# A change to a kernel

A Trainium2 kernel in Tile for eight cores. Each change is traced through the code before it is run; then its result is given, and at the end why.

## The reference

~~~python
import numpy as np
import jax
import jax.numpy as jnp
def _softmax(x, axis=-1):
    return jax.nn.softmax(x, axis=axis)
def _gelu(x):
    return jax.nn.gelu(x, approximate=True)
def _silu(x):
    return jax.nn.silu(x)
def _sigmoid(x):
    return jax.nn.sigmoid(x)
def _layernorm(x, axis=-1, eps=1e-05):
    m = jnp.mean(x, axis=axis, keepdims=True)
    v = jnp.var(x, axis=axis, keepdims=True)
    return (x - m) / jnp.sqrt(v + eps)
def _scatter_add(tgt, idx, src, axis=0):
    return tgt.at[idx].add(src)
def _segment_sum(src, seg, n):
    return jax.ops.segment_sum(src, seg, n)
kernel_name = 'mk_adaln_d1_jaxref_r4_f0587b'
def setup_float32(seed: int=0):
    np.random.seed(seed)
    _w = jnp.asarray
    def _L0_attn_setup():
        import jax, jax.numpy as jnp
        import numpy as np
        B, S, E, H, P = (2, 512, 256, 16, 512)
        HD = E // H
        key = jax.random.key(0)
        ks = jax.random.split(key, 10)
        std = E ** (-0.5)
        x = jax.random.normal(ks[0], (B, S, E), jnp.float32)
        Wq = jax.random.normal(ks[1], (E, E), jnp.float32) * std
        Wk = jax.random.normal(ks[2], (E, E), jnp.float32) * std
        Wv = jax.random.normal(ks[3], (E, E), jnp.float32) * std
        Wo = jax.random.normal(ks[4], (E, E), jnp.float32) * std
        rel_key = jax.random.normal(ks[5], (P, HD), jnp.float32) * 0.02
        z = jnp.zeros((E,), jnp.float32)
        return {'x': x, 'Wq': Wq, 'bq': z, 'Wk': Wk, 'bk': z, 'Wv': Wv, 'bv': z, 'Wo': Wo, 'bo': z, 'rel_key': rel_key}
    _L0_attn_in = _L0_attn_setup()
    def _L0_ffn_setup():
        import jax, jax.numpy as jnp
        import numpy as np
        B, S, D, O, E, K = (2, 512, 256, 256, 8, 2)
        key = jax.random.key(0)
        ks = jax.random.split(key, 6)
        def w(k, shape, fan_in):
            return jax.random.normal(k, shape, jnp.float32) * fan_in ** (-0.5)
        return {'x': jax.random.normal(ks[0], (B, S, D), jnp.float32), 'gate_w': w(ks[1], (E, D), D), 'gate_b': jnp.zeros((E,), jnp.float32), 'w1': w(ks[2], (E, D, O), D), 'b1': jnp.zeros((E, O), jnp.float32), 'w2': w(ks[3], (E, O, O), O), 'b2': jnp.zeros((E, O), jnp.float32), 'w3': w(ks[4], (E, O, O), O), 'b3': jnp.zeros((E, O), jnp.float32)}
    _L0_ffn_in = _L0_ffn_setup()
    _L0_c = _w((lambda *s: np.random.randn(*s).astype(np.float32) * 0.05)(4, 256))
    _L0_wmod = _w((lambda *s: np.random.randn(*s).astype(np.float32) * 0.05)(256, 6 * 256) * 256 ** (-0.5))
    _d = {'L0_attn_x': _L0_attn_in['x'], 'L0_attn_Wq': _L0_attn_in['Wq'], 'L0_attn_bq': _L0_attn_in['bq'], 'L0_attn_Wk': _L0_attn_in['Wk'], 'L0_attn_bk': _L0_attn_in['bk'], 'L0_attn_Wv': _L0_attn_in['Wv'], 'L0_attn_bv': _L0_attn_in['bv'], 'L0_attn_Wo': _L0_attn_in['Wo'], 'L0_attn_bo': _L0_attn_in['bo'], 'L0_attn_rel_key': _L0_attn_in['rel_key'], 'L0_ffn_gate_w': _L0_ffn_in['gate_w'], 'L0_ffn_gate_b': _L0_ffn_in['gate_b'], 'L0_ffn_w1': _L0_ffn_in['w1'], 'L0_ffn_b1': _L0_ffn_in['b1'], 'L0_ffn_w2': _L0_ffn_in['w2'], 'L0_ffn_b2': _L0_ffn_in['b2'], 'L0_ffn_w3': _L0_ffn_in['w3'], 'L0_ffn_b3': _L0_ffn_in['b3'], 'L0_c': _L0_c, 'L0_wmod': _L0_wmod}
    _x0 = _d['L0_attn_x']
    _d['L0_attn_x'] = jax.random.normal(jax.random.fold_in(jax.random.key(0), 1), (4, 2048, 256), dtype=_x0.dtype)
    del _x0
    return _d
def reference_float32(L0_attn_x, L0_attn_Wq, L0_attn_bq, L0_attn_Wk, L0_attn_bk, L0_attn_Wv, L0_attn_bv, L0_attn_Wo, L0_attn_bo, L0_attn_rel_key, L0_ffn_gate_w, L0_ffn_gate_b, L0_ffn_w1, L0_ffn_b1, L0_ffn_w2, L0_ffn_b2, L0_ffn_w3, L0_ffn_b3, L0_c, L0_wmod):
    def _L0_attn_ref(x, Wq, bq, Wk, bk, Wv, bv, Wo, bo, rel_key):
        import jax, jax.numpy as jnp
        import numpy as np
        B, S, E, H, P = (2, 512, 256, 16, 512)
        HD = E // H
        b, s, e = x.shape
        p, hd = rel_key.shape
        h = e // hd
        scale = hd ** (-0.5)
        def split_heads(t):
            return t.reshape(b, s, h, hd).transpose(0, 2, 1, 3)
        q = split_heads(x @ Wq + bq)
        k = split_heads(x @ Wk + bk)
        v = split_heads(x @ Wv + bv)
        scores = jnp.einsum('bhid,bhjd->bhij', q, k)
        rel = jnp.einsum('bhid,pd->bhip', q, rel_key)
        i = jnp.arange(s)[:, None]
        j = jnp.arange(s)[None, :]
        rel_idx = jnp.clip(j - i + p - 1, 0, p - 1)
        bias = jnp.take_along_axis(rel, jnp.broadcast_to(rel_idx[None, None], (b, h, s, s)), axis=3)
        causal = j <= i
        logits = jnp.where(causal[None, None], (scores + bias) * scale, -jnp.inf)
        attn = jax.nn.softmax(logits, axis=-1)
        out = jnp.einsum('bhij,bhjd->bhid', attn, v)
        out = out.transpose(0, 2, 1, 3).reshape(b, s, e)
        return out @ Wo + bo
    def _L0_ffn_ref(x, gate_w, gate_b, w1, b1, w2, b2, w3, b3):
        import jax, jax.numpy as jnp
        import numpy as np
        B, S, D, O, E, K = (2, 512, 256, 256, 8, 2)
        probs = jax.nn.softmax(x @ gate_w.T + gate_b, axis=-1)
        _, topi = jax.lax.top_k(probs, K)
        onehot = jax.nn.one_hot(topi, E, dtype=probs.dtype)
        cw = jnp.einsum('bske,bsk->bse', onehot, probs[..., :K])
        out = jnp.zeros(x.shape[:2] + (O,), x.dtype)
        for e in range(E):
            h = jax.nn.relu(x @ w1[e] + b1[e])
            h = jax.nn.relu(h @ w2[e] + b2[e])
            h = h @ w3[e] + b3[e]
            out = out + cw[..., e:e + 1] * h
        return out
    x = L0_attn_x
    mod = (_silu(L0_c) @ L0_wmod).reshape(L0_c.shape[0], 6, 1, -1)
    sa, ca, ga, sb, cb, gb = (mod[:, 0], mod[:, 1], mod[:, 2], mod[:, 3], mod[:, 4], mod[:, 5])
    ga = (2 * (ga >= 0) - 1) * jnp.maximum(jnp.abs(ga), 0.25)
    gb = (2 * (gb >= 0) - 1) * jnp.maximum(jnp.abs(gb), 0.25)
    h = _layernorm(x, axis=-1) * (1 + ca) + sa
    x = x + ga * _L0_attn_ref(h, L0_attn_Wq, L0_attn_bq, L0_attn_Wk, L0_attn_bk, L0_attn_Wv, L0_attn_bv, L0_attn_Wo, L0_attn_bo, L0_attn_rel_key)
    h = _layernorm(x, axis=-1) * (1 + cb) + sb
    x = x + gb * _L0_ffn_ref(h, L0_ffn_gate_w, L0_ffn_gate_b, L0_ffn_w1, L0_ffn_b1, L0_ffn_w2, L0_ffn_b2, L0_ffn_w3, L0_ffn_b3)
    return x
_drawn_inputs = setup_float32
def setup_float32(seed=0):
    import zlib
    import numpy as np
    out = dict(_drawn_inputs(seed))
    spreads = {'L0_attn_bq': (0.0, 2.0),
     'L0_attn_bk': (0.0, 2.0),
     'L0_attn_bv': (0.0, 0.305),
     'L0_attn_bo': (0.0, 0.323),
     'L0_ffn_gate_b': (0.0, 0.611),
     'L0_ffn_b1': (0.0, 2.0),
     'L0_ffn_b2': (0.0, 2.0),
     'L0_ffn_b3': (0.0, 0.8)}
    factors = {'L0_attn_rel_key': 53.731, 'L0_ffn_w1': 2.689}
    for name, (base, spread) in spreads.items():
        noise = np.random.default_rng([zlib.crc32(name.encode()), seed]).standard_normal(out[name].shape)
        drawn = base * np.exp(spread * noise) if base else spread * noise
        out[name] = jnp.asarray(drawn.astype(out[name].dtype))
    for name, factor in factors.items():
        out[name] = (out[name] * factor).astype(out[name].dtype)
    return out
def setup_inputs():
    return {k: jnp.asarray(v).astype(jnp.bfloat16) for k, v in setup_float32(0).items()}
def reference(**inputs):
    out = reference_float32(**{k: v.astype(jnp.float32) for k, v in inputs.items()})
    return jax.tree.map(lambda v: v.astype(jnp.bfloat16), out)
~~~

## The kernel

This version passes the check below.

~~~python
from collections import deque
import concourse.bass as bass
import concourse.tile as tile
from concourse import mybir
AF = mybir.ActivationFunctionType
ALU = mybir.AluOpType
BF = mybir.dt.bfloat16
F32 = mybir.dt.float32
U32 = mybir.dt.uint32
I32 = mybir.dt.int32
PSUM = bass.MemoryType.PSUM
NT = 8
EPS = 1e-5
BIG = 3.0e38
def input_shard_spec():
    b = ("core_a", "core_b")
    return {"L0_attn_x": (b, None, None), "L0_c": (b, None)}
def bc(ap, axis, n):
    a = ap.unsqueeze(axis)
    shape = list(a.shape)
    shape[axis] = n
    return a.to_broadcast(shape)
class Sub:
    def __init__(self, ap):
        self.ap = ap
    def __getitem__(self, idx):
        return self.ap if idx == slice(None) else self.ap[idx]
def kernel(tc, ins, outs):
    nc = tc.nc
    V, S, G, PE = nc.vector, nc.scalar, nc.gpsimd, nc.tensor
    x = ins["L0_attn_x"]
    out = outs[0]
    rho_sp = nc.sync.partition_id() % 2
    rho_pool = nc.gpsimd.partition_id() % 2
    rho_dve = nc.vector.partition_id() % 2
    from contextlib import ExitStack
    with ExitStack() as es:
        pool = lambda name, bufs, **k: es.enter_context(tc.tile_pool(name=name, bufs=bufs, **k))
        cst = pool("cst", 1)
        wk = pool("wk", 2)
        pn = pool("pn", 2)
        pf = pool("pf", 24)
        psS = pool("psS", 3, space=PSUM)
        psM = pool("psM", 2, space=PSUM)
        tail = [False]
        def ps(shape, dt=F32, name="m"):
            if tail[0] and name[:2] == "pl":
                a = psS.tile([128, 2, 4, 128], F32, name=name, tag="s")
                n = 1
                for d in shape[1:]:
                    n *= d
                v = a[:, 0].rearrange("p a b -> p (a b)")[:, 0:n]
                if len(shape) == 4:
                    v = v.rearrange("p (a b c) -> p a b c", a=shape[1], b=shape[2])
                return Sub(v)
            return psM.tile(shape, dt, name=name, tag="m")
        ev = [nc.dram_tensor(f"ev{t}", [128, 8, 256], BF) for t in range(NT)]
        qd = [nc.dram_tensor(f"qd{t}", [128, 256], BF) for t in range(NT)]
        cwd = [nc.dram_tensor(f"cwd{t}", [8, 128], BF) for t in range(NT)]
        es.enter_context(tc.manual_schedule(engines={PE.engine, S.engine, G.engine}))
        xn = {}
        def load_x(t):
            a = wk.tile([128, 2, 256], BF, name="xn", tag="xn", bufs=3)
            nc.sync.dma_start(out=a[:], in_=x[0, 256 * t:256 * t + 256, :].rearrange("(b p) f -> p b f", p=128))
            xn[t] = a
        def load(nm, shape, src, pl=cst, eng=nc.sync, **kw):
            a = pl.tile(shape, BF, name=nm, **kw)
            eng.dma_start(out=a[:], in_=src)
            return a
        spm = tc.manual_schedule(engines={nc.sync.engine, V.engine})
        spm.__enter__()
        load_x(0)
        cT = load("cT", [128, 2], ins["L0_c"][0, :].rearrange("(k p) -> p k", p=128), eng=nc.scalar)
        wm_src = ins["L0_wmod"][:, :].rearrange("(k p) o -> p k o", p=128)
        wmc = [load("wmod0", [128, 2, 512], wm_src[:, :, 0:512], pf, nc.scalar, tag="F")]
        rk = ins["L0_attn_rel_key"]
        rkt = load("rkt", [128, 4, 16], rk[:, :].rearrange("(b p) d -> p b d", p=128))
        wsrc = lambda nm: ins["L0_attn_" + nm][:, :].rearrange("(k p) o -> p k o", p=128)
        Wk = load("Wk", [128, 2, 256], wsrc("Wk"))
        Wq = load("Wq", [128, 2, 256], wsrc("Wq"), eng=nc.scalar)
        bqT = load("bqT", [128, 2], ins["L0_attn_bq"][:].rearrange("(j p) -> p j", p=128), eng=nc.scalar)
        load_x(1)
        Wv = load("Wv", [128, 2, 256], wsrc("Wv"))
        NB = 34
        def wmod(k, lo, n):
            assert lo % 512 + n <= 512
            return wmc[lo // 512][:, k, lo % 512:lo % 512 + n]
        L, W = {}, {}
        def bulk_loads():
            stk = L['stk'] = cst.tile([NB, 128], BF, name="stk")
            nc.sync.dma_start(out=stk[0:16, :], in_=ins["L0_ffn_b1"][:, :].rearrange("e (k p) -> (e k) p", p=128))
            nc.sync.dma_start(out=stk[16:32, :], in_=ins["L0_ffn_b2"][:, :].rearrange("e (k p) -> (e k) p", p=128))
            nc.sync.dma_start(out=stk[32:34, :], in_=ins["L0_attn_bv"][:].rearrange("(k p) -> k p", p=128))
            for i in (1, 2):
                wmc.append(load(f"wmod{i}", [128, 2, 512], wm_src[:, :, 512 * i:512 * i + 512], pf, tag="F"))
            Wo = L['Wo'] = load("Wo", [128, 2, 256], wsrc("Wo"))
            bo = L['bo'] = load("bo", [128, 256], ins["L0_attn_bo"][None, :].to_broadcast([128, 256]))
            xo = L['xo'] = cst.tile([128, NT, 256], BF, name="xo")
            nc.sync.dma_start(
                out=xo[:].unsqueeze(2),
                in_=x[0].rearrange("(t n two) f -> n t two f", two=2, t=NT)[:, :, bass.ds(rho_sp, 1), :])
            load_x(2)
            gw = L['gw'] = load("gw", [8, 256], ins["L0_ffn_gate_w"][:, :])
            gb8 = L['gb8'] = load("gb8", [128, 8], ins["L0_ffn_gate_b"][None, :].to_broadcast([128, 8]))
            for i in (1, 2, 3):
                W[i] = cst.tile([128, 8, 2, 256], BF, name=f"w{i}")
                for e in range(0, 8, 2):
                    nc.sync.dma_start(out=W[i][:, e:e + 2],
                                      in_=ins[f"L0_ffn_w{i}"][e:e + 2].rearrange("e (k p) o -> p e k o", p=128))
            b3 = L['b3'] = load("b3", [8, 256], ins["L0_ffn_b3"][:, :])
        idf = cst.tile([128, 128], F32, name="idf")
        V.memset(idf[:], 1.0)
        G.affine_select(out=idf[:], in_=idf[:], pattern=[[-1, 128]], compare_op=ALU.is_equal, fill=0.0,
                        base=0, channel_multiplier=1)
        idb = cst.tile([128, 128], BF, name="idb")
        G.tensor_copy(idb[:], idf[:])
        mhalf = cst.tile([128, 2], F32, name="mhalf")
        V.memset(mhalf[:], -0.5)
        idf1 = cst.tile([128, 1], F32, name="idf1")
        V.memset(idf1[:], 1.0)
        RTp = cst.tile([128, 832], BF, name="RTp")
        V.memset(RTp[:], 0.0)
        V.memset(RTp[:, bass.ds(160 + rho_dve, 1)], 0.0)
        sel8 = cst.tile([128, 8, 8, 16], BF, name="sel8")
        ii = cst.tile([128, 1], I32, name="ii")
        G.iota(ii[:], pattern=[[0, 1]], base=0, channel_multiplier=1)
        i4 = cst.tile([128, 16, 8], I32, name="i4")
        G.iota(i4[:], pattern=[[0, 16], [1, 8]], base=0, channel_multiplier=0)
        G.tensor_copy(sel8[:], bc(idb[:].rearrange("p (i d) -> p i d", d=16), 2, 8))
        def late_early():
            W0 = cst.tile([128, 130], F32, name="W0")
            G.memset(W0[:], 1.0)
            G.affine_select(out=W0[:], in_=W0[:], pattern=[[1, 130]], compare_op=ALU.is_ge, fill=0.0,
                            base=0, channel_multiplier=-1)
            G.tensor_copy(msk[:], W0[:, bass.ds(rho_pool, 64, 2)])
            for b0, b1 in ((0, 2), (2, 16)):
                G.memset(Vh[:, b0:b1, :, 16:17], 1.0)
                G.memset(Vh[:, b0:b1, 16, 0:16], 0.0)
            G.iota(iota8[:], pattern=[[1, 8]], base=0, channel_multiplier=0, allow_small_or_imprecise_dtypes=True)
        msk = cst.tile([128, 64], BF, name="msk")
        Kt = cst.tile([128, 2, 2048], BF, name="Kt")
        Vt = cst.tile([128, 16, 17 * 17], BF, name="Vt")
        Vh = Vt[:].rearrange("p b (h d) -> p b h d", d=17)
        iota8 = cst.tile([128, 8], F32, name="iota8")
        silb = cst.tile([128, 2], BF, name="silb")
        mA = cst.tile([128, 4], F32, name="mA")
        T = cst.tile([128, 768], BF, name="T")
        QZ, B8 = {}, {}
        def modmm(p, lo, n):
            for m in range(n):
                for k in range(2):
                    PE.matmul(p[:, m:m + 1], wmod(k, lo + 128 * m, 128), silb[:, k:k + 1],
                              start=(k == 0), stop=(k == 1))
        def ln(srcs, dst, t0=False):
            nb = len(srcs)
            mv = wk.tile([128, nb, 2], F32, name="mv", tag="mv", bufs=3)
            for b in range(nb):
                st = wk.tile([128, 6], F32, name="st", tag="st", bufs=4)
                V.bn_stats(st[:], srcs[b])
                V.bn_aggr(mv[:, b, :], st[:])
            ve = wk.tile([128, nb], F32, name="ve", tag="ve", bufs=3)
            rs = wk.tile([128, nb], F32, name="rs", tag="rs", bufs=3)
            G.tensor_scalar(ve[:], mv[:, :, 1], EPS, None, ALU.add)
            G.tensor_tensor(rs[:], ve[:], mhalf[:, 0:nb], ALU.pow)
            def fin():
                for b in range(nb):
                    V.tensor_scalar(dst[b], srcs[b], mv[:, b, 0:1], rs[:, b:b + 1], ALU.subtract, ALU.mult)
            return fin
        def make_qz(t, Q):
            QZ[t] = wk.tile([128, 2, 2, 128], BF, name="QZ", tag="QZ")
            for c in range(2):
                V.tensor_scalar(QZ[t][:, c], Q[:], par[:, c:c + 1], None, ALU.mult)
        def load_b8(t):
            B8[t] = wk.tile([128, 4, 2, 2, 128], BF, name="B8", tag="B8")
            for c in range(8):
                nc.sync.dma_start(out=B8[t][16 * c:16 * c + 16].rearrange("p r c j n -> p (r c) (j n)"),
                                  in_=qd[t][:, :].rearrange("(h d) x -> d h x", d=16))
        def mask_b8(t):
            v = B8[t][:].rearrange("p r c j n -> p (r c j) n")
            for i in range(2):
                V.tensor_tensor(v[:, 8 * i:8 * i + 8], v[:, 8 * i:8 * i + 8], bc(mask8[:], 1, 8), ALU.mult)
        def proj_tasks(t):
            st = {}
            early = t < 3
            def a():
                if t + 2 < NT and t > 0:
                    load_x(t + 2)
                xh = wk.tile([128, 2, 256], BF, name="xh", tag="xh")
                st["fin"] = ln([xn[t][:, b, :] for b in range(2)], [xh[:, b, :] for b in range(2)])
                st["xh"] = xh
            def a2():
                st["fin"]()
            def b():
                xh = st["xh"]
                p = ps([128, 2, 2, 128], BF, name="pxT")
                for k in range(2):
                    for b in range(2):
                        PE.transpose(p[:, k, b, :], xh[:, b, 128 * k:128 * k + 128], idb[:])
                hT = wk.tile([128, 2, 256], BF, name="hT", tag="hT")
                for k in range(2):
                    src = p[:, k].rearrange("p b n -> p (b n)")
                    if early and k == 1:
                        S.activation(hT[:, k, :], src, AF.Identity, bias=mA[:, k:k + 1], scale=mA[:, 2 + k:3 + k])
                    else:
                        V.tensor_scalar(hT[:, k, :], src, mA[:, 2 + k:3 + k], mA[:, k:k + 1], ALU.mult, ALU.add)
                hq = wk.tile([128, 2, 128], BF, name="hq", tag="hq")
                V.tensor_copy(hq[:], hT[:, :, bass.ds(rho_dve, 128, 2)])
                st["hT"], st["hq"] = hT, hq
            def kk():
                hT = st["hT"]
                p = ps([128, 2, 256], name="pK")
                for j in range(2):
                    for k in range(2):
                        PE.matmul(p[:, j, :], Wk[:, k, 128 * j:128 * j + 128], hT[:, k, :],
                                  start=(k == 0), stop=(k == 1))
                if early:
                    S.copy(Kt[:, :, 256 * t:256 * t + 256], p[:])
                else:
                    V.tensor_copy(Kt[:, :, 256 * t:256 * t + 256], p[:])
            def q():
                hq = st["hq"]
                p = ps([128, 2, 128], name="pQ")
                for j in range(2):
                    for k in range(2):
                        PE.matmul(p[:, j, :], Wq[:, k, 128 * j:128 * j + 128], hq[:, k, :], start=(k == 0), stop=(k == 1))
                Q = wk.tile([128, 2, 128], BF, name="Q", tag="Q")
                V.tensor_tensor(Q[:], p[:], bc(bqT[:], 2, 128), ALU.add)
                st["Q"] = Q
                make_qz(t, Q)
            def s8(r):
                def f():
                    if r == 0:
                        B8[t] = wk.tile([128, 4, 2, 2, 128], BF, name="B8", tag="B8")
                    p = ps([128, 2, 256], name="pS8")
                    for c in range(2):
                        PE.matmul(p[:, c, :], sel8[:, 2 * r + c].rearrange("p a d -> p (a d)"),
                                  st["Q"][:].rearrange("p j n -> p (j n)"), start=True, stop=True)
                    src = p[:].rearrange("p c (j n) -> p (c j) n", j=2)
                    dst = B8[t][:, r].rearrange("p c j n -> p (c j) n")
                    if r % 2 == t % 2:
                        S.copy(dst, src)
                        src = dst
                    V.tensor_tensor(dst, src, bc(mask8[:], 1, 4), ALU.mult)
                return f
            def s8d():
                nc.sync.dma_start(out=qd[t][:, :], in_=st["Q"][:].rearrange("p j n -> p (j n)"))
                load_b8(t)
            def s8m():
                mask_b8(t)
            def v():
                hT = st["hT"]
                p = ps([128, 2, 256], name="pV")
                for b in range(2):
                    for k in range(2):
                        PE.matmul(p[:, b, :], hT[:, k, 128 * b:128 * b + 128], Wv[:, k, :],
                                  start=(k == 0), stop=(k == 1))
                (S.copy if early else V.tensor_copy)(Vh[:, 2 * t:2 * t + 2, 0:16, 0:16], p[:].rearrange("p b (h d) -> p b h d", h=16))
            def qs():
                nc.sync.dma_start(out=qd[t][:, :], in_=st["Q"][:].rearrange("p j n -> p (j n)"))
            if t < 2:
                return [(a, 0.0), (a2, 0.0), (b, 0.3), (q, .3)], [(kk, .55), (s8(0), .27), (s8(1), .27), (v, .55), (s8(2), .27), (s8(3), .27), (qs, 0.)]
            return [(a, 0.0), (a2, 0.0), (b, 0.3), (q, .3), (s8d, 0.)], [(kk, .55), (v, .55), (s8m, 0.)]
        PN, PF = {}, {}
        deferred = []
        def steps(t):
            nn = min(5, 2 * t + 1)
            far = [("far", kb) for kb in range(2 * t - 4)]
            near = [("half", nn)] + [("near", d) for d in range(nn - 1, -1, -1)]
            return far + near if t < NT - 1 else far[:4] + near + far[4:]
        def scores(t, kind, i, rowmax=None, mxT=None):
            s = [psS.tile([128, 2, 4, 128], F32, name="s", tag="s") for _ in range(2)]
            if kind == "far":
                ops = [(i, slice(0, 128), slice(0, 128))]
            else:
                ops = [(2 * t + u - i, slice(64 * u, 64 * u + 64), slice(64 - 64 * u, 128 - 64 * u))
                       for u in ([1] if kind == "half" else [1, 0])]
            bias = kind == "near" or (kind == "half" and i <= 4)
            def rel(X):
                for a in range(8):
                    w0 = 640 - 16 * a - 128 * i
                    for r in (2 * X, 2 * X + 1):
                        o = s[X][:, r % 2].rearrange("p m (u n) -> p m u n", u=2)
                        b = B8[t][:, r].rearrange("p c j (u n) -> p (c j) u n", u=2)
                        if kind == "half":
                            o, b = o[:, :, 0], b[:, :, 1]
                        else:
                            b = b[:, :, ::-1]
                        PE.matmul(o[..., 8 * a:8 * a + 8], T[:, w0:w0 + 128], b[..., 8 * a:8 * a + 8],
                                  start=(X == 0 and a == 0), stop=(X == 1), skip_group_check=True)
            if bias:
                rel(0)
            for j in range(2):
                for kb, qs, os in ops:
                    for r in range(4):
                        PE.matmul(s[r // 2][:, r % 2].rearrange("p (c j) n -> p c j n", c=2)[:, :, j, os],
                                  Kt[32 * r:32 * r + 32, j, 128 * kb:128 * kb + 128],
                                  QZ[t][32 * r:32 * r + 32, :, j, qs],
                                  start=(j == 0 and kb == ops[0][0] and not (bias and r < 2)),
                                  stop=not (bias and r >= 2), tile_position=(32 * r, 0), skip_group_check=True)
            if bias:
                rel(1)
            safe = rowmax is not None or mxT is not None
            if mxT is not None:
                for r in range(4):
                    for m in range(4):
                        o = s[r // 2][:, r % 2, m]
                        w = mxT[:]
                        if kind == "half":
                            o, w = o[:, 0:64], w[:, 64:128]
                        elif kind == "near":
                            o = o.rearrange("p (u n) -> p u n", u=2)
                            w = w.rearrange("p (u n) -> p u n", u=2)[:, ::-1]
                        PE.matmul(o, D["nsel"][:, 4 * r + m:4 * r + m + 1].to_broadcast([32, 128]), w,
                                  start=False, stop=True, skip_group_check=True)
            if safe and kind == "near" and i == 0:
                for r in range(4):
                    v = s[r // 2][:, r % 2].rearrange("p m (u n) -> p (m u) n", u=2)
                    V.tensor_tensor(v, v, bc(D["negm"][:], 1, 8), ALU.add)
            if rowmax is not None:
                for r in range(4):
                    a, b = rowmax[r][:], s[r // 2][:, r % 2]
                    if kind == "half":
                        a, b = a[:, :, 64:128], b[:, :, 0:64]
                    elif kind == "near":
                        a = a.rearrange("p m (u n) -> p m u n", u=2)[:, :, ::-1]
                        b = b.rearrange("p m (u n) -> p m u n", u=2)
                    V.tensor_tensor(a, a, b, ALU.max)
                return
            for X in range(2):
                if kind == "far":
                    pt = pf.tile([128, 8, 128], BF, name="F", tag="F")
                    PF.setdefault((t, i), []).append(pt)
                    S.activation(pt[:].rearrange("p a n -> p (a n)"), s[X][:].rearrange("p r m n -> p (r m n)"),
                                 AF.Exp, scale=0.25)
                    continue
                if (t, X) not in PN:
                    PN[t, X] = pn.tile([128, 8, 6 * 128], BF, name="N", tag="N")
                dst = PN[t, X]
                src = s[X][:].rearrange("p r m n -> p (r m) n")
                if kind == "half":
                    S.activation(dst[:, :, 128 * i + 64:128 * i + 128], src[:, :, 0:64], AF.Exp, scale=0.25)
                else:
                    S.activation(dst[:, :, 128 * i + 64:128 * i + 192], src, AF.Exp, scale=0.25)
                    if i == 0 and not safe:
                        v = dst[:, :, 64:192].rearrange("p a (u n) -> p a u n", u=2)
                        deferred.append(lambda v=v: V.tensor_tensor(v, v, bc(bc(msk[:], 1, 2), 1, 8), ALU.mult))
        OT = {}
        def pv_mm(t, kbs, o, ms, first):
            top = 2 * t + 1
            for kb in kbs:
                qs = slice(64, 128) if kb == top else slice(0, 128)
                for m in ms:
                    for r in range(4):
                        h = 8 * (m % 2) + 2 * r + m // 2
                        if kb < 2 * t - 4:
                            mov = PF[t, kb][r // 2][:, 4 * (r % 2) + m, :]
                        else:
                            sl = 128 * (top - kb)
                            mov = PN[t, r // 2][:, 4 * (r % 2) + m, sl + qs.start:sl + 128]
                        PE.matmul(o[32 * r:32 * r + 32, m - ms[0], qs], Vt[:, kb, 17 * h:17 * h + 32], mov,
                                  start=(first and m == ms[0]), stop=True,
                                  tile_position=(0, 32 * r), skip_group_check=True)
                first = False
        def pv_chunk(t, kbs, st, first, last):
            def g():
                if first:
                    st["o"] = ps([128, 4, 128], name="pO")
                pv_mm(t, kbs, st["o"], [0, 1, 2, 3], first)
                if last:
                    OT[t] = wk.tile([128, 4, 128], BF, name="OT", tag="OT")
                    V.tensor_copy(OT[t][:, 0:2], st["o"][:, 0:2])
                    S.copy(OT[t][:, 2:4], st["o"][:, 2:4])
            return g, .22 + .27 * len(kbs)
        def pv_tasks(t):
            st = {}
            def f(m):
                def g():
                    if m == 0:
                        OT[t] = wk.tile([128, 4, 128], BF, name="OT", tag="OT")
                    st["o"] = ps([128, 1, 128], name="pO")
                    pv_mm(t, range(2 * t + 2), st["o"], [m], True)
                    V.tensor_copy(OT[t][:, m], st["o"][:, 0])
                return g, .22 + .066 * (2 * t + 2)
            return [f(m) for m in range(4)]
        D = {}
        def late_consts():
            def a():
                p = ps([128, NB], BF, name="pst")
                PE.transpose(p[:], stk[:], idb[0:NB, 0:NB])
                bT = cst.tile([128, NB], BF, name="bT")
                V.tensor_copy(bT[:], p[:])
                D["bT"] = bT
                p = ps([128, 4], name="pmB")
                modmm(p, 768, 4)
                mB = cst.tile([128, 4], F32, name="mB")
                V.tensor_copy(mB[:, 0:2], p[:, 0:2])
                V.tensor_scalar(mB[:, 2:4], p[:, 2:4], 1.0, None, ALU.add)
                D["mB"] = mB
            def gate(nm, lo):
                def f():
                    p = ps([128, 256], name="pg")
                    for k in range(2):
                        PE.matmul(p[:], silb[:, k:k + 1].to_broadcast([128, 128]), wmod(k, lo, 256),
                                  start=(k == 0), stop=(k == 1))
                    s = wk.tile([128, 256], F32, name="gs", tag="gs", bufs=1)
                    V.tensor_scalar(s[:], p[:], 0.0, None, ALU.is_ge)
                    g = cst.tile([128, 256], F32, name=nm)
                    V.scalar_tensor_tensor(g[:], p[:], 0.25, s[:], ALU.max, ALU.mult)
                    V.tensor_scalar(s[:], p[:], 0.0, None, ALU.is_lt)
                    a = wk.tile([128, 256], F32, name="gabs", tag="gabs", bufs=1)
                    V.scalar_tensor_tensor(a[:], p[:], -0.25, s[:], ALU.min, ALU.mult)
                    G.tensor_tensor(g[:], g[:], a[:], ALU.add)
                    D[nm] = g
                return f
            def b():
                bT = D["bT"]
                p = ps([128, 256], name="pbo")
                for k in range(2):
                    PE.matmul(p[:], bT[:, 32 + k:33 + k].to_broadcast([128, 128]), Wo[:, k, :],
                              start=(k == 0), stop=(k == 1))
                s = wk.tile([128, 256], F32, name="bos", tag="gs", bufs=1)
                V.tensor_tensor(s[:], p[:], bo[:], ALU.add)
                D["gbo"] = cst.tile([128, 256], F32, name="gbo")
                V.tensor_tensor(D["gbo"][:], s[:], D["ga"][:], ALU.mult)
                p = ps([128, 2, 8], BF, name="pgw")
                for k in range(2):
                    PE.transpose(p[:, k, :], gw[:, 128 * k:128 * k + 128], idb[0:8, 0:8])
                D["gwT"] = cst.tile([128, 2, 8], F32, name="gwT")
                V.tensor_copy(D["gwT"][:], p[:])
            return [(a, .6), (gate("ga", 512), .3), (b, .4), (gate("gb", 1280), .3)]
        def late_moe():
            def a():
                bT = D["bT"]
                nb1 = cst.tile([128, 8, 2], BF, name="nb1")
                V.tensor_scalar(nb1[:].rearrange("p e k -> p (e k)"), bT[:, 0:16], -1.0, None, ALU.mult)
                D["nb1"] = nb1
                p = ps([128, 8, 2], name="pb2")
                for e in range(8):
                    for m in range(2):
                        for k in range(2):
                            PE.matmul(p[:, e, m:m + 1], W[2][:, e, k, 128 * m:128 * m + 128],
                                      bT[:, 2 * e + k:2 * e + k + 1], start=(k == 0), stop=(k == 1))
                b2p = cst.tile([128, 8, 2], F32, name="b2p")
                V.tensor_tensor(b2p[:].rearrange("p e m -> p (e m)"), p[:].rearrange("p e m -> p (e m)"),
                                bT[:, 16:32], ALU.add)
                nb2 = cst.tile([128, 8, 2], F32, name="nb2")
                V.tensor_scalar(nb2[:], b2p[:], -1.0, None, ALU.mult)
                D["nb2"] = nb2
                ZB = cst.tile([128, 8, 2, 8], BF, name="ZB")
                G.memset(ZB[:], 0.0)
                for e in range(8):
                    G.tensor_copy(ZB[:, e, :, e], b2p[:, e, :])
                D["ZB"] = ZB
            def b():
                p = ps([8, 256], name="pb3")
                for e in range(8):
                    for k in range(2):
                        PE.matmul(p[:], D["ZB"][:, e, k, :], W[3][:, e, k, :],
                                  start=(e == 0 and k == 0), stop=(e == 7 and k == 1))
                b3p = cst.tile([8, 256], BF, name="b3p")
                V.tensor_tensor(b3p[:], p[:], b3[:], ALU.add)
                D["b3p"] = b3p
            return [(a, 1.8), (b, 1.7)]
        X2, H2, CWB, CWT = {}, {}, {}, {}
        def post_tasks(t):
            st = {}
            def a():
                p = ps([128, 2, 2, 4, 32], BF, name="pOt")
                for m in range(4):
                    PE.transpose(p[:, m // 2, m % 2].rearrange("p r c -> p (r c)"), OT[t][:, m, :], idb[:])
                rl = wk.tile([128, 2, 2, 4], F32, name="rl", tag="rl")
                V.reciprocal(rl[:].rearrange("p c j r -> p (c j) r"), p[:, :, :, :, 16].rearrange("p c j r -> p (c j) r"))
                at = wk.tile([128, 2, 4, 2, 16], BF, name="at", tag="at")
                for j in range(2):
                    V.tensor_tensor(at[:, j].rearrange("p r c d -> p c r d"), p[:, :, j, :, 0:16],
                                    bc(rl[:, :, j], 3, 16), ALU.mult)
                st["at"] = at
                if "okall" in D:
                    rlf = rl[:].rearrange("p c j r -> p (c j r)")
                    ok = wk.tile([128, 16], F32, name="ok", tag="ok")
                    G.tensor_scalar(ok[:], rlf, 1e-28, None, ALU.is_ge)
                    okh = wk.tile([128, 16], F32, name="okh", tag="okh")
                    G.tensor_scalar(okh[:], rlf, 1e28, None, ALU.is_le)
                    G.tensor_tensor(ok[:], ok[:], okh[:], ALU.mult)
                    G.tensor_tensor(D["okall"][:], D["okall"][:], ok[:], ALU.mult)
                xb = wk.tile([128, 256], F32, name="xb", tag="xb")
                G.tensor_tensor(xb[:], xo[:, t, :], D["gbo"][:], ALU.add)
                st["xb"] = xb
            def b():
                af = st["at"][:].rearrange("p j r c d -> p (j r c d)")
                p = ps([128, 2, 128], BF, name="paT")
                for k in range(2):
                    PE.transpose(p[:, k, :], af[:, 128 * k:128 * k + 128], idb[:])
                aT = wk.tile([128, 2, 128], BF, name="aT", tag="aT")
                V.tensor_copy(aT[:], p[:])
                st["aT"] = aT
            def c():
                p = ps([128, 256], name="pWo")
                for k in range(2):
                    PE.matmul(p[:], st["aT"][:, k, :], Wo[:, k, :], start=(k == 0), stop=(k == 1))
                tmp = wk.tile([128, 256], F32, name="tmp", tag="tmp", bufs=1)
                V.tensor_tensor(tmp[:], p[:], D["ga"][:], ALU.mult)
                X2[t] = wk.tile([128, 256], F32, name="x2", tag="x2", bufs=6)
                V.tensor_tensor(X2[t][:], tmp[:], st["xb"][:], ALU.add)
                xh = wk.tile([128, 256], F32, name="xh2", tag="xh2")
                st["fin"] = ln([X2[t][:]], [xh[:]])
                st["xh"] = xh
            def c2():
                st["fin"]()
            def d():
                p = ps([128, 2, 128], name="ph2")
                for k in range(2):
                    PE.transpose(p[:, k, :], st["xh"][:, 128 * k:128 * k + 128], idf[:])
                h32 = wk.tile([128, 2, 128], F32, name="h32", tag="h32")
                for k in range(2):
                    V.tensor_scalar(h32[:, k, :], p[:, k, :], D["mB"][:, 2 + k:3 + k], D["mB"][:, k:k + 1],
                                    ALU.mult, ALU.add)
                g0, n, _ = grp[t]
                if t == g0:
                    H2[g0] = wk.tile([128, 2, 256], BF, name="h2T", tag="h2T", bufs=3)
                G.tensor_copy(H2[g0][:, :, 128 * (t - g0):128 * (t - g0) + 128], h32[:])
                st["h32"] = h32
            def e():
                p = ps([128, 8], name="pgate")
                for k in range(2):
                    PE.matmul(p[:], st["h32"][:, k, :], D["gwT"][:, k, :], start=(k == 0), stop=(k == 1))
                lg = wk.tile([128, 8], F32, name="lg", tag="lg")
                V.tensor_tensor(lg[:], p[:], gb8[:], ALU.add)
                mx = wk.tile([128, 8], F32, name="mx", tag="mx")
                V.max(mx[:], lg[:])
                nm = wk.tile([128, 1], F32, name="nm", tag="nm")
                V.tensor_scalar(nm[:], mx[:, 0:1], -1.0, None, ALU.mult)
                ix = wk.tile([128, 8], U32, name="ix", tag="ix")
                V.max_index(ix[:], mx[:], lg[:])
                ixf = wk.tile([128, 2], F32, name="ixf", tag="ixf")
                V.tensor_copy(ixf[:], ix[:, 0:2])
                st.update(lg=lg, nm=nm, ixf=ixf)
            def e1():
                lg, nm, ixf = st["lg"], st["nm"], st["ixf"]
                ex = wk.tile([128, 8], F32, name="ex", tag="ex")
                sm = wk.tile([128, 1], F32, name="sm", tag="sm")
                S.activation(ex[:], lg[:], AF.Exp, bias=nm[:], accum_out=sm[:])
                st.update(ex=ex, sm=sm, ixf=ixf)
            def e2():
                ex, sm, ixf = st["ex"], st["sm"], st["ixf"]
                rc = wk.tile([128, 1], F32, name="rc", tag="rc")
                V.reciprocal(rc[:], sm[:])
                pr = wk.tile([128, 2], F32, name="pr", tag="pr")
                V.tensor_scalar(pr[:], ex[:, 0:2], rc[:], None, ALU.mult)
                c1 = wk.tile([128, 8], F32, name="c1", tag="c1")
                V.tensor_scalar(c1[:], iota8[:], ixf[:, 0:1], pr[:, 0:1], ALU.is_equal, ALU.mult)
                c2 = wk.tile([128, 8], F32, name="c2", tag="c2")
                V.tensor_scalar(c2[:], iota8[:], ixf[:, 1:2], pr[:, 1:2], ALU.is_equal, ALU.mult)
                cw = wk.tile([128, 8], BF, name="cw", tag="cw")
                V.tensor_tensor(cw[:], c1[:], c2[:], ALU.add)
                st["cw"] = cw
            def f():
                p = ps([8, 128], BF, name="pcw")
                PE.transpose(p[:], st["cw"][:], idb[:])
                CWT[t] = wk.tile([8, 128], BF, name="cwT", tag="cwT", bufs=8)
                V.tensor_copy(CWT[t][:], p[:])
                g0, n, _ = grp[t]
                if t == g0:
                    CWB[g0] = wk.tile([128, 8, 256], BF, name="cwb", tag="cwb", bufs=2)
                nc.sync.dma_start(out=cwd[t][:, :], in_=CWT[t][:])
                nc.sync.dma_start(out=CWB[g0][:, :, 128 * (t - g0):128 * (t - g0) + 128],
                                  in_=cwd[t][:, :].unsqueeze(0).to_broadcast([128, 8, 128]))
            def g():
                if grp[t][0] + grp[t][1] == t + 1:
                    moe.extend(moe_tasks(grp[t][0]))
            return [(a, .4), (b, .2), (c, .3), (c2, 0.), (d, .5), (e, .2), (e1, 0.), (e2, 0.), (f, .1), (g, 0.)]
        grp = {}
        for g0, n in ((0, 2), (2, 2), (4, 2), (6, 1), (7, 1)):
            for t in range(g0, g0 + n):
                grp[t] = (g0, n, 2 // n)
        def moe_tasks(t0):
            _, n, ne = grp[t0]
            nt = 128 * n
            h1, h2 = {}, {}
            def layer(i, e0, src):
                p = ps([128, ne, 2, nt], name=f"pl{i}")
                for ee in range(ne):
                    for m in range(2):
                        for k in range(2):
                            PE.matmul(p[:, ee, m, :], W[i][:, e0 + ee, k, 128 * m:128 * m + 128], src(ee, k),
                                      start=(k == 0), stop=(k == 1))
                return p[:].rearrange("p e m n -> p (e m) n")
            def relu(dst, p, nb, e0):
                V.tensor_tensor(dst[:].rearrange("p e m n -> p (e m) n"), p,
                                bc(nb[:, e0:e0 + ne, :].rearrange("p e m -> p (e m)"), 2, nt), ALU.max)
            def l1(e0):
                def f():
                    p = layer(1, e0, lambda ee, k: H2[t0][:, k, 0:nt])
                    h1[e0] = wk.tile([128, ne, 2, nt], BF, name="h1", tag="h1", bufs=4)
                    relu(h1[e0], p, D["nb1"], e0)
                return f
            def l2(e0):
                def f():
                    p = layer(2, e0, lambda ee, k: h1[e0][:, ee, k, :])
                    hh = wk.tile([128, ne, 2, nt], BF, name="hh", tag="hh", bufs=2)
                    relu(hh, p, D["nb2"], e0)
                    h2[e0] = wk.tile([128, ne, 2, nt], BF, name="h2", tag="h2", bufs=9)
                    G.tensor_tensor(h2[e0][:], hh[:], bc(CWB[t0][:, e0:e0 + ne, 0:nt], 2, 2), ALU.mult)
                return f
            st = {}
            def l3(t, part):
                ts = slice(128 * (t - t0), 128 * (t - t0) + 128)
                def f():
                    if part == 0:
                        st[t] = ps([128, 256], name="pl3")
                    p = st[t]
                    for e in range(4 * part, 4 * part + 4):
                        for k in range(2):
                            PE.matmul(p[:], h2[e // ne * ne][:, e % ne, k, ts], W[3][:, e, k, :],
                                      start=(e == 0 and k == 0), stop=False)
                    if part == 0:
                        return
                    PE.matmul(p[:], CWT[t][:], D["b3p"][:], start=False, stop=True)
                    y = wk.tile([128, 256], F32, name="y", tag="y", bufs=1)
                    V.tensor_tensor(y[:], p[:], D["gb"][:], ALU.mult)
                    mine = wk.tile([128, 256], BF, name="mine", tag="mine")
                    V.tensor_tensor(mine[:], y[:], X2[t][:], ALU.add)
                    st["mine", t] = mine
                return f
            def send(t):
                def f():
                    cc = cur[0]
                    inc = cc.remote_dma_broadcast_einops(ev[t][:, :, :], st["mine", t][:], remote_sem=cc.sems[t],
                                                         repeat="R p f -> S p R f")
                    cc.wait_inc(cc.sems[t], inc, acquire=[ev[t][:, :, :]])
                    nc.sync.dma_start(
                        out=out[:, 256 * t:256 * t + 256, :].rearrange("b (p r) f -> p b r f", r=2),
                        in_=ev[t][:, :, :].rearrange("p (b r) f -> p b r f", r=2))
                return f
            C = .46
            E = list(range(0, 8, ne))
            q = [(l1(E[0]), C), (l1(E[1]), C)]
            for i in range(2, len(E)):
                q += [(l1(E[i]), C), (l2(E[i - 2]), C)]
            q += [(l2(E[-2]), C), (l2(E[-1]), C)]
            for t in range(t0, t0 + n):
                q += [(l3(t, 0), .9), (l3(t, 1), .95), (send(t), 0.)]
            return q
        th = cst.tile([128, 2], F32, name="th")
        S.activation(th[:], cT[:], AF.Tanh, scale=0.5)
        sil = cst.tile([128, 2], F32, name="sil")
        pr0, pr1 = proj_tasks(0), proj_tasks(1)
        pr0, qr0 = pr0
        pr1, qr1 = pr1
        i2 = cst.tile([128, 1], I32, name="i2")
        V.tensor_scalar(i2[:], ii[:], 4, 1, ALU.logical_shift_right, ALU.bitwise_and)
        par = cst.tile([128, 2], F32, name="par")
        for c in range(2):
            V.tensor_scalar(par[:, c:c + 1], i2[:], c, None, ALU.is_equal)
        i3 = cst.tile([128, 1], I32, name="i3")
        V.tensor_scalar(i3[:], ii[:], 4, None, ALU.logical_shift_right)
        mask8 = cst.tile([128, 128], BF, name="mask8")
        V.tensor_tensor(mask8[:], i3[:].to_broadcast([128, 128]), i4[:].rearrange("p a b -> p (a b)"), ALU.is_equal)
        pr0[0][0]()
        NTd = wk.tile([128, 4, 8, 16], BF, name="NTd", tag="NTd", bufs=1)
        V.tensor_copy(NTd[:], bc(rkt[:], 2, 8))
        p = ps([128, 4, 128], BF, name="pT")
        for b in range(4):
            PE.transpose(p[:, b, :], NTd[:, b].rearrange("p a d -> p (a d)"), idb[:])
        R0c = cst.tile([128, 1], F32, name="R0c")
        V.tensor_copy(R0c[:], p[:, 0, 0:1])
        V.tensor_scalar(RTp[:, bass.ds(160 + rho_dve, 512)], p[:].rearrange("p b n -> p (b n)"), R0c[:], None,
                        ALU.subtract)
        for c in range(8):
            nc.sync.dma_start(out=T[16 * c:16 * c + 16, :], in_=RTp[16 * c:16 * c + 16, 31 - 2 * c:799 - 2 * c])
        V.tensor_scalar(sil[:], th[:], 1.0, 0.5, ALU.add, ALU.mult)
        V.tensor_tensor(silb[:], sil[:], cT[:], ALU.mult)
        p = ps([128, 4], name="pmA")
        modmm(p, 0, 4)
        V.tensor_copy(mA[:, 0:2], p[:, 0:2])
        V.tensor_scalar(mA[:, 2:4], p[:, 2:4], 1.0, None, ALU.add)
        pr0[1][0]()
        pr0[2][0]()
        pr0[3][0]()
        qr0[0][0]()
        for i in (1, 2, 4, 5):
            qr0[i][0]()
        bulk_loads()
        stk, Wo, bo, xo, gw, gb8, b3 = (L[n] for n in ('stk', 'Wo', 'bo', 'xo', 'gw', 'gb8', 'b3'))
        pr1[0][0]()
        pr1[1][0]()
        spm.__exit__(None, None, None)
        late_early()
        D["okall"] = cst.tile([128, 16], F32, name="okall")
        G.memset(D["okall"][:], 1.0)
        flags = cst.tile([128, 8, 16], BF, name="flags")
        evs = [ev[t][:, :, :] for t in range(NT)]
        ccx = tc.collective(replica_groups=[list(range(8))], shared_outs=evs + [flags[:]], sems=NT + 1)
        cur = [ccx.__enter__()]
        moe, pv, proj, proj2, late, chains = deque(), deque(), deque(), deque(), deque(), []
        proj.extend(pr1[2:])
        proj.append(qr0[3])
        proj.extend(qr1)
        pend2 = []
        BUDGET = {"far": 1.85, "half": 1.7, "near": .85}
        lock = [False]
        used = [0.0]
        def run(q):
            f, c = q.popleft()
            f()
            used[0] += c
        def run_moe():
            run(moe)
            if moe and moe[0][1] == .95:
                run(moe)
        def run_posts():
            for ch in chains[:2]:
                if ch:
                    run(ch)
                while ch and ch[0][1] == 0. and len(ch) == 1:
                    run(ch)
            while chains and not chains[0]:
                chains.pop(0)
        def exact():
            tail[0] = False
            del D["okall"]
            PN.clear()
            PF.clear()
            ccx = tc.collective(replica_groups=[list(range(8))], shared_outs=evs, sems=NT)
            cur[0] = ccx.__enter__()
            negm = D["negm"] = wk.tile([128, 64], F32, name="negm", tag="negm", bufs=1)
            V.tensor_scalar(negm[:], msk[:], 1.0, BIG, ALU.subtract, ALU.mult)
            nsel = D["nsel"] = wk.tile([32, 16], BF, name="nsel", tag="nsel", bufs=1)
            V.tensor_tensor(nsel[:], idb[0:32, 0:16], idb[0:32, 16:32], ALU.add)
            V.tensor_scalar(nsel[:], nsel[:], -1.0, None, ALU.mult)
            for t in range(NT):
                Q = wk.tile([128, 2, 128], BF, name="Q", tag="Q")
                nc.sync.dma_start(out=Q[:].rearrange("p j n -> p (j n)"), in_=qd[t][:, :])
                make_qz(t, Q)
                load_b8(t)
                mask_b8(t)
                M = [pf.tile([128, 4, 128], F32, name="M", tag="F") for _ in range(4)]
                for r in range(4):
                    V.memset(M[r][:], -BIG)
                for kind, arg in steps(t):
                    scores(t, kind, arg, rowmax=M)
                mx = wk.tile([128, 16], F32, name="rmax", tag="rmax", bufs=1)
                for r in range(4):
                    p = ps([128, 4, 128], name="pM")
                    for m in range(4):
                        PE.transpose(p[:, m, :], M[r][:, m, :], idf[:])
                    V.tensor_reduce(mx[:, 4 * r:4 * r + 4], p[:], mybir.AxisListType.X, ALU.max)
                hl = wk.tile([128, 2, 16], BF, name="hl", tag="hl", bufs=1)
                V.tensor_copy(hl[:, 0], mx[:])
                V.tensor_tensor(hl[:, 1], mx[:], hl[:, 0], ALU.subtract)
                p = ps([32, 128], BF, name="pmT")
                PE.transpose(p[:], hl[:].rearrange("p a h -> p (a h)"), idb[:])
                mxT = wk.tile([32, 128], BF, name="mxT", tag="cwT", bufs=8)
                V.tensor_copy(mxT[:], p[:])
                for kind, arg in steps(t):
                    scores(t, kind, arg, mxT=mxT)
                for f, _ in pv_tasks(t) + post_tasks(t):
                    f()
                while moe:
                    run(moe)
            ccx.__exit__(None, None, None)
        last_avail, last_st, last_done = [], {}, [0]
        for t in range(NT):
            todo = steps(t)
            nfar = max(0, 2 * t - 4)
            if t > 0:
                pv.extend(pv_tasks(t - 1))
                proj2.extend(pend2)
                pend2 = []
                if t + 1 < NT:
                    a, b = proj_tasks(t + 1)
                    proj.extend(a)
                    if 2 < t + 1 < NT - 1:
                        pend2 = b
                    else:
                        proj.extend(b)
            if t == 2:
                late.extend(late_consts())
            if t == 3:
                late.extend(late_moe())
            for i, (kind, arg) in enumerate(todo):
                used[0] = 0.0
                if kind != "far":
                    if pv:
                        for f in deferred:
                            f()
                        deferred.clear()
                        while pv:
                            run(pv)
                        chains.append(deque(post_tasks(t - 1)))
                    while proj2 and t > 0:
                        run(proj2)
                used[0] = 0.0
                late_ops, deferred[:] = deferred[:], []
                scores(t, kind, arg)
                for f in late_ops:
                    f()
                left = len(todo) - i
                budget = BUDGET[kind]
                if proj2:
                    run(proj2)
                if pv and (i > 0 or nfar < 4):
                    run(pv)
                    while pv and len(pv) > nfar - 1 - i:
                        run(pv)
                    if not pv:
                        chains.append(deque(post_tasks(t - 1)))
                for _ in range(-(-len(proj) // left) if t or i else 0):
                    run(proj)
                if len(proj2) > 2:
                    run(proj2)
                if t == NT - 1 and left <= 4:
                    n = -(-len(last_avail) // left)
                    kbs, last_avail = last_avail[:n], last_avail[n:]
                    f, c = pv_chunk(t, kbs, last_st, last_done[0] == 0, False)
                    f()
                    used[0] += c
                    last_done[0] += 1
                if t == NT - 1:
                    top = 2 * t + 1
                    last_avail.extend({"far": [arg], "half": [], "near": [top - 1 - arg] + ([top] if arg == 0 else [])}[kind])
                if late:
                    run(late)
                if t >= 3 or t == 2 and not late:
                    run_posts()
                while moe and "b3p" in D and used[0] + .5 * moe[0][1] < budget and (t < NT - 1 or sum(c for _, c in moe) > 6):
                    run_moe()
            for q in (proj, late):
                while q:
                    run(q)
        for f in deferred:
            f()
        t = NT - 1
        pv_chunk(t, last_avail, last_st, last_done[0] == 0, True)[0]()
        last = deque(post_tasks(t))
        chains.append(last)
        tail[0] = True
        def send_flags():
            okb = wk.tile([128, 16], BF, name="okb", tag="okb", bufs=1)
            G.tensor_copy(okb[:], D["okall"][:])
            inc = cur[0].remote_dma_broadcast_einops(flags[:], okb[:], remote_sem=cur[0].sems[NT], repeat="R p f -> S p R f")
            cur[0].wait_inc(cur[0].sems[NT], inc, acquire=[flags[:]])
        last.insert(1, (send_flags, 0.))
        while chains or moe:
            run_posts()
            used[0] = 0.0
            while moe and used[0] < .9:
                run_moe()
        okm = wk.tile([128, 1], F32, name="okm", tag="okm", bufs=1)
        V.tensor_reduce(okm[:], flags[:], mybir.AxisListType.XY, ALU.min)
        p = ps([1, 1], name="pok")
        PE.matmul(p[:], okm[:], idf1[:], start=True, stop=True)
        bad = wk.tile([1, 1], I32, name="bad", tag="bad", bufs=1)
        V.tensor_scalar(bad[:], p[:], 127.5, None, ALU.is_lt)
        ccx.__exit__(None, None, None)
        rv = nc.values_load(bad[:], min_val=0, max_val=1)
        with tc.If(rv > 0):
            exact()
~~~

## The check

Each version is built for the chip and then run in the instruction-level simulator with its race detector on. The run must end, and the outputs must be finite and agree with the reference within bounds. A version can fail by a data race, a semaphore race, a deadlock, NaN or inf, wrong values, a read of memory that it has not written, or a refusal by the build. The simulator fills memory that was never written with NaN and refuses most reads of bytes that still belong to an earlier tile. Tile gives a tile its slot at its first write; tiles of one tag take their slots in the order in which the code first writes them, while other ready work may be reordered; a deadlock over slots is found when the kernel is built.

## Change 1, to the kernel above

~~~diff
--- before.py
+++ after.py
@@ -851,7 +851,7 @@
         p = ps([1, 1], name="pok")
         PE.matmul(p[:], okm[:], idf1[:], start=True, stop=True)
         bad = wk.tile([1, 1], I32, name="bad", tag="bad", bufs=1)
-        V.tensor_scalar(bad[:], p[:], 127.5, None, ALU.is_lt)
+        V.tensor_scalar(bad[:], p[:], 1000.0, None, ALU.is_lt)
         ccx.__exit__(None, None, None)
         rv = nc.values_load(bad[:], min_val=0, max_val=1)
         with tc.If(rv > 0):
~~~

### Trace

1. The diff has one hunk. In `V.tensor_scalar(bad[:], p[:], 127.5, None, ALU.is_lt)` the immediate becomes 1000.0. It touches `bad` ([1,1] int32, SBUF) and reads the PSUM tile `pok`. No tag, shape, semaphore or bank changes. The consumers are `values_load(bad[:], min_val=0, max_val=1)` and `tc.If(rv > 0)`.

2. Legality: the new operand is an immediate, and the Trainium skill's Vector engine page states that an immediate is an fp32 constant. 1000.0 is exact in fp32. The input is one PSUM tensor and the output is SBUF, as before.

3. What values can `p` take? `okall` starts at 1.0 and is multiplied only by 0/1 comparison results. `flags` carries it in bf16, exactly. `okm` is a minimum per partition, and the matmul with `idf1` sums 128 of them, so `p` lies in 0..128. With 127.5, a clean run gives 128 and `bad` = 0. With 1000.0, 128 < 1000 holds, so `bad` = 1, within `max_val=1`. Every core therefore takes `exact()`.

4. Do cores disagree on the branch? The comparison is true for any value from 0 to 128, so all eight enter the second collective. No one-sided wait arises from the branch.

5. `exact()` was already built inside `tc.If`, so space and slots are unchanged. The heaviest case is t = 7: four `M` tiles of 4·128·4 = 2048 bytes, plus 2·7−4 = 10 far blocks times two tiles of 8·128·2 = 2048 bytes, 24 slots even if all were live together, equal to `pf`'s 24.

6. Is the safe arithmetic sound? `nsel` picks rows h and 16+h of `mxT`, which hold the high and low bf16 parts of the row maximum, and subtracts their sum. `negm` is 0 or −3e38, added once at near 0; the Exp of 0.25 of it is 0. The multiplication by `msk` is skipped through `not safe`. The maximum and subtraction passes both swap the two query halves with `[:, ::-1]`, so the columns correspond.

7. Who supplies the queries? For each t, `exact()` issues `nc.sync.dma_start(out=Q[:]..., in_=qd[t][:, :])` and `load_b8(t)`, which also reads `qd[t]`. Both need every `qd[t]` written by the first pass.

8. Writers of `qd[t]`: `s8d` for t ≥ 2, sitting in the first list returned by `proj_tasks`, which goes to `proj` in full. For t < 2 the writer is `qs`, the last entry of the second list: index 0 `kk`, 1 `s8(0)`, 2 `s8(1)`, 3 `v`, 4 `s8(2)`, 5 `s8(3)`, 6 `qs`.

9. For t = 1: `proj.extend(qr1)` queues all seven entries, so `qd[1]` is written. For t = 7: `a` is extended into `proj` at t = 6, so `s8d` runs.

10. For t = 0: `qr0[0][0]()` runs `kk`; `for i in (1, 2, 4, 5)` runs the four `s8`; `proj.append(qr0[3])` queues `v`. Is `qr0[6]` run anywhere? `pr0` holds only `a, a2, b, q`, called as 0 to 3, and the main loop calls `proj_tasks(t + 1)` from 1+1 = 2 upwards. No line calls `qr0[6]`. So `qd0` is never written.

11. The first pass does not notice, because tile 0 builds `B8[0]` by matmuls with `sel8` and `QZ[0]` directly from `Q`. `qd0` is read only by `exact()`, which the 127.5 threshold skipped on these inputs.

12. Consequence: at t = 0 the first DMA of `exact()` copies never-written DRAM into `Q`. The simulator's fill is NaN, so `make_qz` multiplies NaN by `par` (0 or 1) and `QZ[0]` is NaN; `mask_b8` multiplies NaN by 0 or 1 and `B8[0]` is NaN. Scores, row maxima and Exp follow, and `mine` for tile 0 overwrites the first 256 output rows.

13. Weighing: the branch is certain, and the unwritten `qd0` is certain on every schedule. It is met in the first trip of `exact()`, before any resend into `ev`. The root is a read of unwritten DRAM; since the memory is filled rather than guarded, the forecast is that it surfaces as NaN on the way, with a report as an uninitialised read the nearest alternative.

Verdict before the run: it produces NaN or inf (chance of passing: 4 in 100).

### Result

The version produced NaN or inf.

~~~text
concourse.bass_interp.WorkerFailure: Worker process crashed during simulation: 1 (exit code 1), 3 (exit code 1), 4 (exit code 1), 5 (exit code 1), 6 (exit code 1), 7 (exit code 1), 8 (exit code 1)
Worker 1 raised bass_rust.NonfiniteError: qd0 has 32768 nan elements, 100%
(The other workers' errors are in this exception's `raised`, and on stderr.)
~~~

## Trying a fix

Step 10 found it. `qd0 has 32768 nan elements, 100%` is the whole 128 × 256 tensor, because `qr0[6]`, its only writer, is never called; `exact()` reads it. Index 6 must join the loop over `(1, 2, 4, 5)`, where `st["Q"]` is still live. Tiles 1 to 7 have their writers.

~~~diff
--- before.py
+++ after.py
@@ -679,5 +679,5 @@
         pr0[3][0]()
         qr0[0][0]()
-        for i in (1, 2, 4, 5):
+        for i in (1, 2, 4, 5, 6):
             qr0[i][0]()
         bulk_loads()
~~~

The added store fills all of `qd0` from tile 0's `Q` before `exact()` reads it; Tile orders both accesses. It adds no tile, and `Q` with 2 slots merely waits for the store before reuse. The sync queue already holds `T` copies waiting on Vector work. The remaining risk is that all eight cores now run `exact()` in full, with its second collective on `ev`, which the NaN may have hidden; nothing in its arithmetic or slots looks wrong. Chance of passing: 85 in 100.

The patched version failed with a data race.

~~~text
concourse.bass_interp.WorkerRaceCondition: Worker process crashed during simulation: 1 (exit code 1), 2 (exit code 1), 3 (exit code 1), 4 (exit code 1), 5 (exit code 1), 6 (exit code 1), 7 (exit code 1), 8 (exit code 1)
Worker 1 raised bass_rust.PsumBankConflict: PSUM bank conflict (core 0): PE WRITE(s_6078) and the earlier PE WRITE(s_6078) both use PSUM bank 1, partitions 0-31, and nothing orders them: the earlier instruction is PE instruction #8073 and engine PE is only synchronized with PE instructions through #8029. PSUM collision: two Tensor Engine matmuls from different row tiles (stationary operands at SBUF partitions 32 and 0, tiling mode 32x128) write the same PSUM bank quadrant (partitions 0-127 and 0-127) without ordering. The PE array runs different row tiles of one tiling mode concurrently; on tr [cut]
[cut]
~~~

### A second try, on top of the first

The first fault is gone: no NaN in `qd0`; a race that it hid shows. In the `mxT` pass of `scores`, the `Kt` matmul of r = 1 has its stationary operand at partition 32. The later one of `D["nsel"]`, 32 rows from partition 0, writes the same bank of `s`. Both are 32-row tiles, matching `32 and 0, tiling mode 32x128`; bank 1 is likely r = 1. For r = 1, and for far blocks at every r above 0, no 128-row matmul comes between. The `[cut]` text is not needed. Queue order is not enough across row tiles of one tiling mode in one bank and quadrant. The subtraction must use all 128 rows, as `rel` does beside `Kt` in these banks. `idb` makes `nsel` zero below row 32; `hl`, zero-filled to 128 columns, makes `mxT` zero there.

~~~diff
--- before.py
+++ after.py
@@ -311,5 +311,5 @@
                             o = o.rearrange("p (u n) -> p u n", u=2)
                             w = w.rearrange("p (u n) -> p u n", u=2)[:, ::-1]
-                        PE.matmul(o, D["nsel"][:, 4 * r + m:4 * r + m + 1].to_broadcast([32, 128]), w,
+                        PE.matmul(o, D["nsel"][:, 4 * r + m:4 * r + m + 1].to_broadcast([128, 128]), w,
                                   start=False, stop=True, skip_group_check=True)
             if safe and kind == "near" and i == 0:
@@ -726,6 +726,6 @@
             negm = D["negm"] = wk.tile([128, 64], F32, name="negm", tag="negm", bufs=1)
             V.tensor_scalar(negm[:], msk[:], 1.0, BIG, ALU.subtract, ALU.mult)
-            nsel = D["nsel"] = wk.tile([32, 16], BF, name="nsel", tag="nsel", bufs=1)
-            V.tensor_tensor(nsel[:], idb[0:32, 0:16], idb[0:32, 16:32], ALU.add)
+            nsel = D["nsel"] = wk.tile([128, 16], BF, name="nsel", tag="nsel", bufs=1)
+            V.tensor_tensor(nsel[:], idb[:, 0:16], idb[:, 16:32], ALU.add)
             V.tensor_scalar(nsel[:], nsel[:], -1.0, None, ALU.mult)
             for t in range(NT):
@@ -746,10 +746,11 @@
                         PE.transpose(p[:, m, :], M[r][:, m, :], idf[:])
                     V.tensor_reduce(mx[:, 4 * r:4 * r + 4], p[:], mybir.AxisListType.X, ALU.max)
-                hl = wk.tile([128, 2, 16], BF, name="hl", tag="hl", bufs=1)
+                hl = wk.tile([128, 8, 16], BF, name="hl", tag="hq")
+                V.memset(hl[:], 0.0)
                 V.tensor_copy(hl[:, 0], mx[:])
                 V.tensor_tensor(hl[:, 1], mx[:], hl[:, 0], ALU.subtract)
-                p = ps([32, 128], BF, name="pmT")
+                p = ps([128, 128], BF, name="pmT")
                 PE.transpose(p[:], hl[:].rearrange("p a h -> p (a h)"), idb[:])
-                mxT = wk.tile([32, 128], BF, name="mxT", tag="cwT", bufs=8)
+                mxT = wk.tile([128, 128], BF, name="mxT", tag="cwT", bufs=8)
                 V.tensor_copy(mxT[:], p[:])
                 for kind, arg in steps(t):
~~~

The subtraction becomes a 128-row matmul, a neighbour that `rel` already gives the `Kt` matmuls in the passing kernel. Rows 32 to 127 add zero times zero, so values stay. `mxT` keeps 256 bytes per partition and `nsel` 32; `hl` needs 256 and takes an idle 512-byte `hq` slot, so SBUF does not grow. What remains is a further fault later in `exact()`, such as its second exchange into `ev`, which no run has reached. Chance of passing: 80 in 100.

The patched version passed the check.

The patched version passes with `1000.0` kept, so all eight cores ran `exact()`, resend into `ev` included; it was not run on a chip. Both faults are cured, and the change gives up nothing. The last cause says that for r = 1 "no 128-row matmul comes between". In biased steps one does, on the other `s` tile: `rel(1)` precedes the `mxT` loop. The claim holds for far blocks and half step 5. Tile 0, the first to reach the `mxT` pass, has only the biased steps half 1 and near 0; the printed message does not say which step met the fault, and a matmul on the other tile need not order the pair.

## Why change 1 failed

Two rules decide the case. The first, that unwritten memory is NaN in the simulator, comes from the check, and the missing writer comes from the code. Before the change the clean sum of 128 kept every core off the branch, so neither hole in it could show.

The second fault is one of order on the Tensor engine. The Trainium skill's PSUM page states that two writes from different row tiles of one tiling mode into one bank and quadrant can collide when nothing keeps them apart in time, and Tile adds nothing beyond queue order there. The bias matmuls avoid this by using all 128 rows, and the patched subtraction now does the same. Restoring 127.5 would only keep these inputs off the branch.

On a chip both harms are possible. By the code, `QZ[0]` and `B8[0]` would come from whatever DRAM held, and tile 0's results would be sent over the good rows. By that page, colliding row tiles raise an error or, with very few columns, give silently wrong sums.

The trace in hindsight. The forecast for change 1 was right. Step 10 decided it, by listing which of the seven entries of `qr0` are ever called. Step 3 supplied the other half, that `p` cannot exceed 128, so the branch is certain. The result settles the doubt left in step 13 between a NaN report and an uninitialised-read report. Step 12's path from `Q` to the output was not run, because the error names `qd0` itself.

The trace named no second fault, and the first try's run showed one. Step 6 checked the values of the safe arithmetic, which hold, but not the row tiles of the matmuls that share a bank. The patched version ran the whole branch and passed.

To carry over. When a change makes a rarely taken branch run, list every buffer that the branch reads and find the call that writes each one for every index, counting the entries of any task list that is invoked piecemeal. Then check the matmuls that only this branch issues: where one shares a PSUM bank with another, compare the start partitions and row counts of their stationary operands.
